# A change to a kernel

A Trainium2 kernel in raw Bass. Each change is traced through the code before it is run; then its result is given, and at the end why.

## The inputs

From the reference program:

~~~python
kernel_name = 'mk_adaln_attn_ffn_d1_seqx_r8_3fd736'
~~~

The reference program's inputs, by name, type and shape:

~~~text
x: float32 [4, 256, 256]
cond_2048: float32 [4, 256]
L0_cond_W_ih: float32 [256, 768]
L0_cond_W_hh: float32 [256, 768]
L0_cond_b_ih: float32 [768]
L0_cond_b_hh: float32 [768]
L0_attn_Wq: float32 [256, 2048]
L0_attn_bq: float32 [2048]
L0_attn_Wk: float32 [256, 2048]
L0_attn_bk: float32 [2048]
L0_attn_Wv: float32 [256, 2048]
L0_attn_bv: float32 [2048]
L0_attn_Wo: float32 [2048, 256]
L0_attn_bo: float32 [256]
L0_cond2_W_emb: float32 [256, 512]
L0_cond2_b_emb: float32 [512]
L0_cond2_g_norm: float32 [256]
L0_cond2_W_qkv: float32 [256, 768]
L0_cond2_g_q: float32 [16]
L0_cond2_g_k: float32 [16]
L0_cond2_W_out: float32 [256, 256]
L0_ffn_gate_w: float32 [16, 256]
L0_ffn_expert_gate_up: float32 [16, 352, 256]
L0_ffn_expert_down: float32 [16, 256, 176]
L0_ffn_shared_gate_up: float32 [1408, 256]
L0_ffn_shared_down: float32 [256, 704]
L0_ffn_shared_gate_vec: float32 [1, 256]
~~~

## The kernel

This version passes the check below. Parts that the changes do not touch are left out, as marked.

~~~python
from contextlib import ExitStack
import numpy as np
import concourse.bass as bass
from concourse import mybir
P = 128
F32 = mybir.dt.float32
F32R = mybir.dt.float32r
FP16 = mybir.dt.float16
ACT = mybir.ActivationFunctionType
ALU = mybir.AluOpType
AX = mybir.AxisListType
B, T, D = 4, 256, 256
J = D // P
NT = B * T
TILES = NT // P
HALF = 512
H2, DH2 = 16, 16
TC = T // P
# ... lines 19 to 22 left out
QB = T // H1
LEADING = 2 * QB
LATE = 2
class Count:
    def __init__(self, sem):
        self.sem, self.n = sem, 0
# ... lines 29 to 40 left out
def ahead(nc, stack, tag, shapes, sems, place=None):
    tensors = cut(place, shapes.values()) if place is not None else [
        stack.enter_context(nc.sbuf_tensor(f"{n}_{tag}", s, F32)) for n, s in shapes.items()]
    held = dict(zip(shapes, tensors))
    for name in sems:
        held[name] = stack.enter_context(nc.semaphore(f"{name}_{tag}"))
    return held
def gru_block(nc, dram, wq, gruT, QT, load_ahead):
    WS, HS = 32.0, 16.0
    GS = WS * HS
    with ExitStack() as ctx:
        def sb(name, shape, dt=F32):
            return ctx.enter_context(nc.sbuf_tensor(name, shape, dt))
        def sem(name):
            return ctx.enter_context(nc.semaphore(name))
# ... lines 56 to 67 left out
        bias = sb("bias_rows", [P, 4 * D], FP16)
        const = sb("const", [P, B * QB], FP16)
        condT = sb("condT", [P, J, B])
# ... lines 71 to 84 left out
        wq_one, wq_ready, g_one, g_ready = sem("wq_one"), sem("wq_ready"), sem("g_one"), sem("g_ready")
# ... lines 86 to 90 left out
        add, times = new_scan[:, 0:24], new_scan[:, 24:48]
# ... lines 92 to 348 left out
def attention_block(nc, dram, held, wq, gruT, QT, x1, load_ahead):
    scale = float(DH1) ** -0.5
    units = H1 * B
    with ExitStack() as ctx:
        def sb(name, shape, dt=F32):
            return ctx.enter_context(nc.sbuf_tensor(name, shape, dt))
        def sem(name):
            return ctx.enter_context(nc.semaphore(name))
        mask, ident, bo, wkv, wo = held["mask"], held["ident"], held["bo"], held["wkv"], held["wo"]
# ... lines 358 to 361 left out
        probs = sb("probs", [P, 2, 3 * P])
# ... lines 363 to 378 left out
        rsum = sb("rsum", [P, 2, TC])
        rinv = sb("rinv", [P, 2, TC])
# ... lines 381 to 391 left out
        qh_ready, s_psum, k_psum, v_psum, t_psum, o_psum, op_done = (sem(n) for n in (
            "qh_ready", "s_psum", "k_psum", "v_psum", "t_psum", "o_psum", "op_done"))
        k_ready, v_ready, pT_ready, oT_hi_ready, oT_ready = (sem(n) for n in (
            "k_ready", "v_ready", "pT_ready", "oT_hi_ready", "oT_ready"))
        max_ready, nmax_ready, exp_done, rinv_ready, p_ready, x1_ready = (sem(n) for n in (
            "max_ready", "nmax_ready", "exp_done", "rinv_ready", "p_ready", "x1_ready"))
# ... lines 398 to 447 left out
            def score_unit(par, b, bank):
                for tc in range(TC):
                    mm = pe.matmul(bank[:, tc * P:(2 * tc + 1) * P],
                                   qh[:, par, b, tc * P:(tc + 1) * P],
                                   kh[:, par, b, 0:(tc + 1) * P], start=True, stop=True)
                mm.then_inc(s_psum, 1)
# ... lines 454 to 533 left out
        def _(act):
# ... lines 535 to 559 left out
            def head(i, h, par, last):
                for b in range(B):
# ... lines 562 to 572 left out
                    nc.scalar.activation(oT_hi[:], OB[:, 0:T], ACT.Identity,
                                         bias=wo[:, par, D:D + 1]).then_inc(oT_hi_ready, 1)
            heads(act, head)
        @block.vector
        def _(dve):
# ... lines 578 to 591 left out
            def maxima(n, par, bank):
                dve.wait_ge(s_psum, n + 1)
                nc.vector.memset(waiter[:], 0.0)
                for tc in range(TC):
                    c = slice(tc * P, (2 * tc + 1) * P)
                    a = nc.vector.tensor_tensor_reduce(
                        out=logits[:, par, c], in0=bank[:, c], in1=mask[:, c], scale=scale,
                        scalar=-3.0e38, op0=ALU.add, op1=ALU.max, accum_out=rmax[:, par, tc:tc + 1])
                a.then_inc(max_ready, 1)
                dve.wait_ge(max_ready, n + 1)
                nc.vector.tensor_scalar(nmax[:, par, :], rmax[:, par, :], -1.0, None,
                                        ALU.mult).then_inc(nmax_ready, 1)
            def inverse(n, par):
                dve.wait_ge(exp_done, n + 1)
                nc.vector.reciprocal(rinv[:, par, :], rsum[:, par, :]).then_inc(rinv_ready, 1)
# ... lines 607 to 610 left out
            def head(i, h, par, last):
                for b in range(B):
# ... lines 613 to 616 left out
                    dve.wait_ge(t_psum, u + 1)
# ... lines 618 to 622 left out
                    nc.vector.scalar_tensor_tensor(out=oT_lo[:], in0=OB[:, 0:T],
                                                   scalar=wo[:, par, D:D + 1],
                                                   in1=oT_hi[:].bitcast(F32), op0=ALU.add,
                                                   op1=ALU.subtract).then_inc(oT_ready, 1)
# ... lines 627 to 637 left out
        def _(pool):
            def query(h, par):
                if isinstance(h, int):
                    src = QT[:, h + 2].rearrange("p b r c -> p b (r c)")
                else:
                    src = QT[:, bass.ds(h + 2, 1)].rearrange("p o b r c -> p (o b) (r c)")
                nc.gpsimd.tensor_copy(qh[:, par], src).then_inc(qh_ready, 1)
            def weights(n, par):
                pool.wait_ge(rinv_ready, n + 1)
# ... lines 647 to 652 left out
            def split(raw, hi, lo, loaded, count, written, n, done):
                pool.wait_ge(loaded, count)
                nc.gpsimd.tensor_tensor(waiter_p[:], raw[0:1, 0:1], raw[0:1, 0:1], ALU.add)
                nc.gpsimd.tensor_copy(hi, raw).then_inc(written, 1)
                pool.wait_ge(written, n)
                nc.gpsimd.tensor_tensor(lo, raw, hi.bitcast(F32), ALU.subtract).then_inc(done, 1)
# ... lines 659 to 668 left out
            def head(i, h, par, last):
                for b in range(B):
# ... lines 671 to 674 left out
                    if b == 2 and not isinstance(h, int):
                        split_key(par, 16 * i + 32, h + 2)
                    if b == 3 and not last:
                        split_out(1 - par, 16 * (i + par) + 16, h + 2)
# ... lines 679 to 706 stand in the diff
        ss = sb("ss", [P, TILES])
        rms = sb("rms", [P, TILES])
# ... lines 709 to 750 stand in the diff
        @block.tensor
        def _(pe):
# ... lines 753 to 916 stand in the diff
                                               accum_out=ss[:, i:i + 1]).then_inc(ss_ready, 1)
            dve.wait_ge(emb_act, 4)
            nc.vector.tensor_scalar(gain[:].rearrange("p j b -> p (j b)"),
                                    emb[:, 0:J, :].rearrange("p j b -> p (j b)"), 1.0, None,
                                    ALU.add).then_inc(gain_ready, 1)
            dve.wait_ge(gain_ready, 1)
            for j in range(J):
                a = nc.vector.tensor_scalar(gain[:, j, :], gain[:, j, :], gnorm[:, j:j + 1], None,
                                            ALU.mult)
            a.then_inc(gain_ready, 1)
            dve.wait_ge(rms_ready, 1)
            nc.vector.reciprocal(rstd[:], rms[:]).then_inc(rstd_ready, 1)
            dve.wait_ge(rstd_ready, 1)
# ... lines 930 to 1044 stand in the diff
def ffn_loads(sp, dram, a):
    sp.dma_start(a["gw"][:], dram["gw"]).then_inc(a["w_in"], 16)
    sp.dma_start(a["ident"][:], dram["ident"]).then_inc(a["w_in"], 16)
    sp.dma_start(a["wf"][:, 0], dram["wf"][0]).then_inc(a["wf_in0"], 16)
    sp.dma_start(a["wf"][:, 1], dram["wf"][1]).then_inc(a["wf_in1"], 16)
def ffn_block(nc, dram, held, x1, yT, out):
# ... lines 1051 to 1053 left out
    with ExitStack() as ctx:
        def sb(name, shape, dt=F32):
            return ctx.enter_context(nc.sbuf_tensor(name, shape, dt))
        def sem(name):
            return ctx.enter_context(nc.semaphore(name))
        gw, ident = held["gw"], held["ident"]
        wf = held["wf"]
# ... lines 1061 to 1066 left out
        mx = sb("mxr", [P, TILES])
# ... lines 1068 to 1089 left out
        w_in, wf_in = held["w_in"], (held["wf_in0"], held["wf_in1"])
        y_hi_ready, y_lo_ready = sem("y_hi_ready"), sem("y_lo_ready")
        lg_psum, chain, exps, cw_ready, ct_psum, ct_done, es_done = (sem(n) for n in (
# ... lines 1093 to 1100 left out
        t_psum, fin_ready, stored = (sem(n) for n in (
# ... lines 1102 to 1105 left out
        def _(sp):
# ... lines 1107 to 1111 left out
            out_rows = out.rearrange("(i p) d -> p i d", p=P)
# ... lines 1113 to 1118 left out
        def _(pe):
# ... lines 1120 to 1138 left out
            def product(dst, par, c0, hf, ready):
                n = 0
                for j in range(J):
                    cols = slice((c0 + j) * P, (c0 + j + 1) * P)
# ... lines 1143 to 1147 left out
            def summed(par, hf):
                for m in range(J):
                    cols = slice((4 + m) * P, (5 + m) * P)
# ... lines 1151 to 1282 left out
        def _(pool):
# ... lines 1284 to 1290 left out
            with pool.Fori(0, NCH // 2) as i:
                for par in range(2):
# ... lines 1293 to 1295 left out
                    nc.gpsimd.tensor_tensor(waiter[:], wf[0:1, par, 0:1], wf[0:1, par, 0:1], ALU.add)
                    for cols, written, ready in ((slice(0, 4 * P), hi_written, gu_ready),
# ... lines 1298 to 1303 left out
                        nc.gpsimd.tensor_tensor(w_lo[:, par, cols], wf[:, par, cols],
                                                w_hi[:, par, cols].bitcast(F32),
                                                ALU.subtract).then_inc(ready, 1)
def program(nc, dram, out):
    with ExitStack() as late:
        def sb(stack, name, shape):
            return stack.enter_context(nc.sbuf_tensor(name, shape, F32))
# ... lines 1311 to 1314 left out
        with ExitStack() as early:
            gruT = sb(early, "gruT", [P, J, B, LEADING + T])
            QT = sb(early, "QT", [P, 2 + H1, B, QB, H1])
# ... lines 1318 to 1321 left out
        yT = sb(late, "yT", [P, J, NT])
# ... lines 1323 to 1325 left out
def laid_out(x, cond_2048, L0_cond_W_ih, L0_cond_W_hh, L0_cond_b_ih, L0_cond_b_hh, **w):
    def rows_in(a):
        return np.ascontiguousarray(a.reshape(J, P, -1).transpose(1, 0, 2))
    def cols(a):
        return np.ascontiguousarray(a.reshape(-1, P).T)
    def heads_of(w):
        return w.reshape(J, P, H1, DH1).transpose(2, 1, 0, 3).reshape(H1, P, J * DH1)
    tri = np.where(np.tri(P, dtype=bool), 0.0, -1e30).astype(np.float32)
    d = {
# ... lines 1335 to 1348 left out
        "condT": rows_in(cond_2048.T), "ident": np.eye(P, dtype=np.float32),
    }
    def hidden(gu, shared):
        a = np.concatenate([gu.reshape(E * INTER, D), shared])
        return np.concatenate([a, np.zeros((NCH * P - HID, D), a.dtype)])
# ... lines 1354 to 1357 left out
    owner = np.minimum(np.arange(NCH * P) // INTER, E)
    owner[HID:] = -1
    rows = np.where(np.arange(P) < 64, np.arange(P) % 32, P)
    select = (owner[None, :] == rows[:, None]).astype(np.float32)
    d.update({
        "wemb": rows_in(w["L0_cond2_W_emb"]), "bemb": cols(w["L0_cond2_b_emb"]),
        "gnorm": cols(w["L0_cond2_g_norm"]), "wqkv": rows_in(w["L0_cond2_W_qkv"]),
# ... lines 1365 to 1371 stand in the diff
                              down.reshape(NCH, P, D),
                              select.reshape(P, NCH, P).transpose(1, 0, 2)], 2),
    })
    return {k: np.ascontiguousarray(a) for k, a in d.items()}
def kernel(**inputs):
    import concourse.bacc as bacc
    from concourse.bass_utils import run_bass_kernel_spmd
    arrays = laid_out(**{k: np.asarray(v) for k, v in inputs.items()})
    nc = bacc.Bacc("TRN2", target_bir_lowering=False, num_devices=1)
    dram = {n: nc.dram_tensor(f"in_{n}", a.shape, F32, kind="ExternalInput").ap()
            for n, a in arrays.items()}
    out = nc.dram_tensor("out", [NT, D], F32, kind="ExternalOutput").ap()
# ... lines 1384 to 1386 left out
~~~

## The check

Each version is built for the chip and then run in the instruction-level simulator with its race detector on. The run must end, and the outputs must be finite and agree with the reference within bounds. A version can fail by a data race, a semaphore race, a deadlock, NaN or inf, wrong values, a read of memory that it has not written, or a refusal by the build. The simulator fills memory that was never written with NaN and refuses most reads of bytes that still belong to an earlier tile.

## Change 1, to the kernel above

~~~diff
--- before.py
+++ after.py
@@ -679,28 +679,32 @@
                     if not (last and b == B - 1):
                         weights(u + 1, (b + 1) % 2)
             heads(pool, head)
-ADALN_LOADS = ("wemb", "bemb", "gnorm", "condT", "wqkv", "gqk", "wout", "ident", "parity")
+ADALN_LOADS = ("wemb", "bemb", "gnorm", "condT", "wqkv", "gqk", "wout", "ident")
 def adaln_buffers(nc, stack, place):
     return ahead(nc, stack, "adaln", {
         "wemb": [P, J, 2 * D], "bemb": [P, 4], "gnorm": [P, J], "condT": [P, J, B],
-        "wqkv": [P, J, 3 * D], "gqk": [P, 2 * D], "wout": [P, J, D], "ident": [P, P],
-        "parity": [P, 2]}, ("w_in",), place)
+        "wqkv": [P, J, 3 * D], "gqk": [P, 2 * D], "wout": [P, J, D], "ident": [P, P]},
+        ("w_in",), place)
 def adaln_loads(sp, dram, a):
     for name in ADALN_LOADS:
         sp.dma_start(a[name][:], dram[name]).then_inc(a["w_in"], 16)
 def adaln_block(nc, dram, held, x1, yT, load_ahead):
     eps, scale = 1e-6, float(DH2) ** -0.5
-    PAIRS = TILES * H2 // 2
-    RUN = 2 * TC + 1
-    LEAD, PPT = 3, H2 // 2
+    UNIT = 64.0
+    SLOT, WIDE = DH2, 4 * DH2
+    HP = H2 // 2
+    QUADS = B * H2 // 4
+    LEAD = 5
+    ROT = 5
     with ExitStack() as ctx:
         def sb(name, shape, dt=F32):
             return ctx.enter_context(nc.sbuf_tensor(name, shape, dt))
         def sem(name):
             return ctx.enter_context(nc.semaphore(name))
         wemb, bemb, gnorm, condT = held["wemb"], held["bemb"], held["gnorm"], held["condT"]
-        wqkv, gqk, wout = held["wqkv"], held["gqk"], held["wout"]
-        ident, parity = held["ident"], held["parity"]
+        wqkv, gqk, wout, ident = held["wqkv"], held["gqk"], held["wout"], held["ident"]
+        ident16 = sb("ident16", [P, P], FP16)
+        g_both = sb("g_both", [P, D])
         emb = sb("emb", [P, 4, B])
         gain = sb("gain", [P, J, B])
         epst = sb("epst", [P, 1])
@@ -709,42 +713,70 @@
         rstd = sb("rstd", [P, TILES])
         xn = sb("xn", [P, TILES, D])
         xnT = sb("xnT", [P, J, NT])
-        qk = sb("qk", [P, TILES, 2 * D])
+        qk = sb("qk", [P, 2, 2 * D])
         sq = sb("sq", [P, 2, 2 * D])
-        ss2 = sb("ss2", [P, TILES, 32])
-        rms2 = sb("rms2", [P, TILES, 32])
-        rstd2 = sb("rstd2", [P, TILES, 32])
-        v = sb("v", [P, TILES, H2 // 2, 2, 2, DH2])
-        qT_hi, qT_lo = (sb(f"qT_{part}", [P, J, NT], F32R) for part in ("hi", "lo"))
-        kT_hi, kT_lo = (sb(f"kT_{part}", [P, J, B, 2, T], F32R) for part in ("hi", "lo"))
-        mx = sb("mx", [P, 4, 2])
-        nmx = sb("nmx", [P, 4, 2])
-        rsum = sb("rsum2", [P, TILES, H2])
-        rinv = sb("rinv2", [P, TILES, H2])
-        probs = sb("probs2", [P, 4, 2, T])
-        pT = sb("pT", [P, 4, HALF])
+        ss2 = sb("ss2", [P, TILES, 2 * H2])
+        rms2 = sb("rms2", [P, TILES, 2 * H2])
+        rstd2 = sb("rstd2", [P, TILES, 2 * H2])
+        v = sb("v", [P, TILES, H2, 2 * DH2])
+        q_rows = sb("q_rows", [P, TILES, H2, WIDE], FP16)
+        k_rows = sb("k_rows", [P, TILES, H2, WIDE], FP16)
+        qT = sb("qT", [P, HP, NT], FP16)
+        kT = sb("kT", [P, HP, NT], FP16)
+        mx = sb("mx", [P, TILES, H2])
+        pT = sb("pT", [P, 2, 4, TC, T])
+        o_raw = sb("o_raw", [P, 2, T])
+        rinv = sb("rinv2", [P, 2, TC, 4])
+        o = sb("o", [P, TILES, D])
         oT = sb("oT2", [P, J, NT])
-        bk = [ctx.enter_context(nc.psum_tensor(f"cb{i}", [P, HALF], F32)) for i in range(8)]
+        bk = [ctx.enter_context(nc.psum_tensor(f"cb{i}", [P, HALF], F32)) for i in range(7)]
+        turn = ctx.enter_context(nc.psum_tensor("turn", [P, 2 * HALF], FP16))
         w_in = held["w_in"]
         emb_psum, emb_act, gain_ready = (sem(n) for n in ("emb_psum", "emb_act", "gain_ready"))
+        eps_ready, ident_ready, pads, g_ready = (sem(n) for n in (
+            "eps_ready", "ident_ready", "pads", "g_ready2"))
         ss_ready, rms_ready, rstd_ready, xn_ready = (sem(n) for n in (
             "ss_ready", "rms_ready", "rstd_ready", "xn_ready"))
-        xt_psum, xt_done, qk_psum, qk_done, v_psum, v_done = (sem(n) for n in (
-            "xt_psum", "xt_done", "qk_psum2", "qk_done", "v_psum2", "v_done"))
-        sq_ready, ss2_ready, rms2_ready, rstd2_ready, qn_dve, qn_pool, qn_part = (sem(n) for n in (
-            "sq_ready", "ss2_ready", "rms2_ready", "rstd2_ready", "qn_dve", "qn_pool", "qn_part"))
-        qn_part_pool = sem("qn_part_pool")
-        t_psum, tq_done, tk_done = sem("t_psum2"), sem("tq_done"), sem("tk_done")
-        tq_hi, tk_hi = sem("tq_hi"), sem("tk_hi")
-        sc_psum, mx_ready, nmx_ready, exp_done = (sem(n) for n in (
-            "sc_psum", "mx_ready", "nmx_ready", "exp_done2"))
-        tr_psum, pt_dve, pt_act, pv_done = (sem(n) for n in (
-            "tr_psum", "pt_dve", "pt_act", "pv_done"))
-        v_zero, rinv_ready, norm_done, ot_done, y_psum, y_done = (sem(n) for n in (
-            "v_zero", "rinv_ready2", "norm_done", "ot_done2", "y_psum", "y_done"))
+        xt_psum, xt_done, qk_psum, v_psum, v_done = (sem(n) for n in (
+            "xt_psum", "xt_done", "qk_psum2", "v_psum2", "v_done"))
+        sq_ready, ss2_ready, rms2_ready, rstd2_ready, qk_ready = (sem(n) for n in (
+            "sq_ready", "ss2_ready", "rms2_ready", "rstd2_ready", "qk_ready2"))
+        kg_ready, q_hi, k_hi, q_lo, k_lo = (sem(n) for n in ("kg_ready", "q_hi", "k_hi", "q_lo", "k_lo"))
+        qt_psum, qt_done, kt_psum, kt_done = (sem(n) for n in ("qt_psum", "qt_done", "kt_psum", "kt_done"))
+        sc_psum, mx_done, shift_hi, shift_lo = (sem(n) for n in (
+            "sc_psum", "mx_done", "shift_hi", "shift_lo"))
+        q2_psum, q2_done, ct_psum, exp_done = (sem(n) for n in (
+            "q2_psum", "q2_done", "ct_psum2", "exp_done2"))
+        pv_psum, raw_done, ot_psum, rinv_ready, norm_done = (sem(n) for n in (
+            "pv_psum", "raw_done", "ot_psum", "rinv_ready2", "norm_done"))
+        yo_psum, yo_done, y_psum, y_done = (sem(n) for n in ("yo_psum", "yo_done", "y_psum", "y_done"))
         block = ctx.enter_context(nc.Block())
         def tile_cols(i):
             return slice(i * P, (i + 1) * P)
+        def batch_cols(b):
+            return slice(b * T, (b + 1) * T)
+        def slots(rows, i):
+            return rows[:, i].rearrange("p h (s d) -> p h s d", d=DH2)
+        def heads_of(columns):
+            return columns.rearrange("p (h d) -> p h d", d=DH2)
+        score_units = [(i, q) for i in range(TILES) for q in range(H2 // 4)]
+        weight_units = [(b, hp) for b in range(B) for hp in range(HP)]
+        lead = 2 * LEAD
+        order = [("score", n) for n in range(lead)]
+        for g in range(QUADS):
+            for n in (2 * g, 2 * g + 1):
+                order.append(("weight", n))
+                if n + lead < len(score_units):
+                    order.append(("score", n + lead))
+        uses = [(kind, 2 * n + e) for kind, n in order for e in range(2)]
+        place = {use: n for n, use in enumerate(uses)}
+        def bank_of(kind, n):
+            return bk[place[kind, n] % ROT]
+        def freed(eng, kind, n):
+            at = place[kind, n] - ROT
+            if at >= 0:
+                kind, n = uses[at]
+                eng.wait_ge(mx_done if kind == "score" else exp_done, n + 1)
         @block.sync
         def _(sp):
             load_ahead(sp)
@@ -753,164 +785,233 @@
             pe.wait_ge(w_in, 16 * len(ADALN_LOADS))
             for m in range(4):
                 for j in range(J):
-                    mm = pe.matmul(bk[7][:, m * B:(m + 1) * B], wemb[:, j, m * P:(m + 1) * P],
+                    mm = pe.matmul(bk[6][:, m * B:(m + 1) * B], wemb[:, j, m * P:(m + 1) * P],
                                    condT[:, j, :], start=(j == 0), stop=(j == J - 1))
             mm.then_inc(emb_psum, 1)
             for n in range(B * J):
                 b, j = n // J, n % J
-                if n >= 4:
-                    pe.wait_ge(xt_done, n - 3)
+                if n >= 2:
+                    pe.wait_ge(xt_done, n - 1)
                 for tc in range(TC):
                     i = b * TC + tc
                     pe.wait_ge(xn_ready, i + 1)
-                    mm = pe.transpose(bk[n % 4][:, tile_cols(tc)], xn[:, i, j * P:(j + 1) * P],
+                    mm = pe.transpose(bk[n % 2][:, tile_cols(tc)], xn[:, i, j * P:(j + 1) * P],
                                       ident[:])
                 mm.then_inc(xt_psum, 1)
+            def rows_turned(rows, i, psum):
+                for hp in range(HP):
+                    mm = pe.transpose(turn[:, hp * P:(hp + 1) * P],
+                                      rows[:, i, 2 * hp:2 * hp + 2, :].rearrange("p h n -> p (h n)"),
+                                      ident16[:])
+                mm.then_inc(psum, 1)
             pe.wait_ge(emb_act, 4)
-            for step in range(TILES + RUN):
-                if step >= RUN and (step - RUN) % TC == 0:
-                    b = (step - RUN) // TC
-                    pe.wait_ge(xt_done, B * J)
-                    pe.wait_ge(qn_dve, b + 1)
-                    pe.wait_ge(qn_pool, b + 1)
-                    for n in range(2 * J):
-                        which, j = n // J, n % J
-                        if b >= 1:
-                            pe.wait_ge((tq_done, tk_done)[which], J * (b - 1) + j + 1)
-                        c0 = which * D + j * P
-                        for tc in range(TC):
-                            mm = pe.transpose(bk[n][:, tile_cols(tc)],
-                                              qk[:, b * TC + tc, c0:c0 + P], ident[:])
-                        mm.then_inc(t_psum, 1)
-                if step >= TILES:
-                    continue
-                i = step
-                pe.wait_ge(xt_done, J * (i // TC + 1))
-                if i >= 2:
-                    pe.wait_ge(qk_done, i - 1)
-                    pe.wait_ge(v_done, i - 1)
+            pe.wait_ge(ident_ready, 1)
+            for step in range(TILES + 2):
+                if step < TILES:
+                    i = step
+                    pe.wait_ge(xt_done, J * (i // TC + 1))
+                    if i >= 2:
+                        pe.wait_ge(qk_ready, i - 1)
+                    for j in range(J):
+                        mm = pe.matmul(bk[2 + i % 2][:], xnT[:, j, tile_cols(i)], wqkv[:, j, 0:2 * D],
+                                       start=(j == 0), stop=(j == J - 1))
+                    mm.then_inc(qk_psum, 1)
+                    if i >= 2:
+                        pe.wait_ge(v_done, i - 1)
+                    for j in range(J):
+                        mm = pe.matmul(bk[4 + i % 2][:, 0:D], xnT[:, j, tile_cols(i)],
+                                       wqkv[:, j, 2 * D:3 * D], start=(j == 0), stop=(j == J - 1))
+                    mm.then_inc(v_psum, 1)
+                if step >= 2:
+                    i = step - 2
+                    pe.wait_ge(pads, 3)
+                    pe.wait_ge(q_hi, i + 1)
+                    pe.wait_ge(q_lo, i + 1)
+                    if i:
+                        pe.wait_ge(kt_done, i)
+                    rows_turned(q_rows, i, qt_psum)
+                    pe.wait_ge(k_hi, i + 1)
+                    pe.wait_ge(k_lo, i + 1)
+                    pe.wait_ge(qt_done, i + 1)
+                    rows_turned(k_rows, i, kt_psum)
+            def score_unit(n):
+                i, q = score_units[n]
+                for e in range(2):
+                    freed(pe, "score", 2 * n + e)
+                for c in range(2):
+                    for e in range(2):
+                        rows = slice(64 * e, 64 * e + 64)
+                        mm = pe.matmul(bank_of("score", 2 * n + e)[:, c * T:(c + 1) * T],
+                                       qT[rows, 2 * q + c, tile_cols(i)],
+                                       kT[rows, 2 * q + c, batch_cols(i // TC)],
+                                       start=True, stop=True, tile_position=(64 * e, 0))
+                mm.then_inc(sc_psum, 1)
+            def weight_unit(n):
+                b, hp = weight_units[n]
+                for e in range(2):
+                    freed(pe, "weight", 2 * n + e)
+                for kc in range(TC):
+                    for e in range(2):
+                        rows = slice(64 * e, 64 * e + 64)
+                        mm = pe.matmul(bank_of("weight", 2 * n + e)[:, kc * T:(kc + 1) * T],
+                                       kT[rows, hp, tile_cols(b * TC + kc)],
+                                       qT[rows, hp, batch_cols(b)],
+                                       start=True, stop=True, tile_position=(64 * e, 0))
+                mm.then_inc(ct_psum, 1)
+            def values(g):
+                b, q = g // 4, g % 4
+                pe.wait_ge(exp_done, 4 * (g + 1))
+                if g >= 2:
+                    pe.wait_ge(norm_done, g - 1)
+                for kc in range(TC):
+                    for c in range(4):
+                        mm = pe.matmul(bk[5 + g % 2][32 * c:32 * c + 32, 0:T],
+                                       v[:, b * TC + kc, 4 * q + c, :], pT[:, g % 2, c, kc, :],
+                                       start=(kc == 0), stop=(kc == TC - 1),
+                                       tile_position=(0, 32 * c))
+                mm.then_inc(pv_psum, 1)
+            def out_turned(g):
+                pe.wait_ge(raw_done, g + 1)
+                for tc in range(TC):
+                    mm = pe.transpose(bk[5 + g % 2][:, T + tc * P:T + (tc + 1) * P],
+                                      o_raw[:, g % 2, tc * P:(tc + 1) * P], ident[:])
+                mm.then_inc(ot_psum, 1)
+            def queries_again(i):
+                pe.wait_ge(shift_lo, i + 1)
+                if i:
+                    pe.wait_ge(q2_done, i)
+                if i >= TC and i % TC == 0 and i // TC >= 2:
+                    pe.wait_ge(y_done, i // TC - 1)
+                rows_turned(q_rows, i, q2_psum)
+            turn32 = turn[:].bitcast(F32)
+            def batch_out(b):
+                pe.wait_ge(norm_done, 4 * (b + 1))
+                if b:
+                    pe.wait_ge(y_done, b)
+                pe.wait_ge(q2_done, min(TILES, TC * (b + 2)))
                 for j in range(J):
-                    mm = pe.matmul(bk[4 + i % 2][:], xnT[:, j, tile_cols(i)], wqkv[:, j, 0:2 * D],
-                                   start=(j == 0), stop=(j == J - 1))
-                mm.then_inc(qk_psum, 1)
-                for j in range(J):
-                    mm = pe.matmul(bk[6 + i % 2][:, 0:D], xnT[:, j, tile_cols(i)],
-                                   wqkv[:, j, 2 * D:3 * D], start=(j == 0), stop=(j == J - 1))
-                mm.then_inc(v_psum, 1)
-            pe.wait_ge(tq_done, J * B)
-            pe.wait_ge(tk_done, J * B)
-            def scores(n):
-                i, j, p = n // PPT, n // 4 % J, n % 4
-                rows = slice(32 * p, 32 * p + 32)
-                if n >= 4:
-                    pe.wait_ge(exp_done, n - 3)
-                for n, (q, k) in enumerate(((qT_hi, kT_hi), (qT_hi, kT_lo), (qT_lo, kT_hi))):
-                    mm = pe.matmul(bk[p][:], q[rows, j, tile_cols(i)],
-                                   k[rows, j, i // TC].rearrange("p e t -> p (e t)"),
-                                   start=(n == 0), stop=(n == 2), tile_position=(32 * p, 0))
-                mm.then_inc(sc_psum, 1)
-            def pv_pair(n):
-                i, g, p = n // PPT, n // 4, n % 4
-                pe.wait_ge((pt_dve, pt_act)[n % 2], n // 2 + 1)
-                if p == 0 and g >= 2:
-                    pe.wait_ge(ot_done, g - 1)
-                for k in range(2 * TC):
-                    e, sc = k // TC, k % TC
-                    mm = pe.matmul(bk[6 + g % 2][32 * p:32 * p + 32, 0:P],
-                                   v[:, (i // TC) * TC + sc, n % PPT, e].rearrange("p z d -> p (z d)"),
-                                   pT[:, n % 4, k * P:(k + 1) * P], start=(k == 0),
-                                   stop=(k == 2 * TC - 1), tile_position=(0, 32 * p))
-                mm.then_inc(pv_done, 1)
-            for n in range(LEAD):
-                scores(n)
+                    for tc in range(TC):
+                        mm = pe.transpose(turn32[:, j * T + tc * P:j * T + (tc + 1) * P],
+                                          o[:, b * TC + tc, j * P:(j + 1) * P], ident[:])
+                mm.then_inc(yo_psum, 1)
+            def batch_product(b):
+                pe.wait_ge(yo_done, b + 1)
+                for m in range(J):
+                    for j in range(J):
+                        mm = pe.matmul(turn32[:, m * T:(m + 1) * T], wout[:, j, m * P:(m + 1) * P],
+                                       oT[:, j, batch_cols(b)], start=(j == 0), stop=(j == J - 1))
+                mm.then_inc(y_psum, 1)
+            pe.wait_ge(qt_done, TILES)
+            pe.wait_ge(kt_done, TILES)
             pe.wait_ge(v_done, TILES)
-            for n in range(PAIRS):
-                if n % 2 == 0:
-                    for m in range(n + LEAD, min(n + LEAD + 2, PAIRS)):
-                        scores(m)
-                pe.wait_ge(norm_done, n + 1)
-                if n >= 2:
-                    pe.wait_ge((pt_dve, pt_act)[n % 2], n // 2)
-                for k in range(2 * TC):
-                    mm = pe.transpose(bk[4 + n % 2][:, k * P:(k + 1) * P],
-                                      probs[:, n % 4, k // TC, k % TC * P:(k % TC + 1) * P], ident[:])
-                mm.then_inc(tr_psum, 1)
-                if n >= 2:
-                    pv_pair(n - 2)
-            pv_pair(PAIRS - 2)
-            pv_pair(PAIRS - 1)
-            for n in range(4):
-                m, half = n % 2, n // 2
-                pe.wait_ge(ot_done, PAIRS // 8 * (half + 1))
-                for j in range(J):
-                    mm = pe.matmul(bk[4 + n][:], wout[:, j, m * P:(m + 1) * P],
-                                   oT[:, j, half * HALF:(half + 1) * HALF],
-                                   start=(j == 0), stop=(j == J - 1))
-                mm.then_inc(y_psum, 1)
-        def transposed(eng, n):
-            eng.wait_ge(tr_psum, n + 1)
-            if n >= 4:
-                eng.wait_ge(pv_done, n - 3)
-            if n % 2:
-                nc.scalar.activation(pT[:, n % 4, :], bk[4 + n % 2][:], ACT.Copy) \
-                    .then_inc(pt_act, 1)
-            else:
-                nc.vector.tensor_copy(pT[:, n % 4, :], bk[4 + n % 2][:]).then_inc(pt_dve, 1)
+            for n in range(lead):
+                score_unit(n)
+            for i in range(TC):
+                queries_again(i)
+            for g in range(QUADS):
+                b, q = g // 4, g % 4
+                if q == 0:
+                    pe.wait_ge(q2_done, TC * (b + 1))
+                for n in (2 * g, 2 * g + 1):
+                    weight_unit(n)
+                    if n + lead < len(score_units):
+                        score_unit(n + lead)
+                if g:
+                    values(g - 1)
+                if g >= 2:
+                    out_turned(g - 2)
+                if q >= 2 and b + 1 < B:
+                    queries_again(TC * (b + 1) + q - 2)
+                if q == 1 and b:
+                    batch_out(b - 1)
+                    batch_product(b - 1)
+            values(QUADS - 1)
+            out_turned(QUADS - 2)
+            out_turned(QUADS - 1)
+            batch_out(B - 1)
+            batch_product(B - 1)
         @block.scalar
         def _(act):
+            act.wait_ge(w_in, 16 * len(ADALN_LOADS))
+            nc.scalar.activation(ident16[:], ident[:], ACT.Copy).then_inc(ident_ready, 1)
             act.wait_ge(emb_psum, 1)
             for m in range(4):
-                nc.scalar.activation(emb[:, m, :], bk[7][:, m * B:(m + 1) * B], ACT.Identity,
+                nc.scalar.activation(emb[:, m, :], bk[6][:, m * B:(m + 1) * B], ACT.Identity,
                                      bias=bemb[:, m:m + 1]).then_inc(emb_act, 1)
-            act.wait_ge(ss_ready, TILES + 1)
+            act.wait_ge(eps_ready, 1)
+            act.wait_ge(ss_ready, TILES)
             nc.scalar.activation(rms[:], ss[:], ACT.Sqrt, bias=epst[:],
                                  scale=1.0 / D).then_inc(rms_ready, 1)
             act.wait_ge(gain_ready, 2)
             for n in range(B * J):
                 b, j = n // J, n % J
                 act.wait_ge(xt_psum, n + 1)
-                nc.scalar.activation(xnT[:, j, b * T:(b + 1) * T], bk[n % 4][:, 0:T], ACT.Identity,
+                nc.scalar.activation(xnT[:, j, batch_cols(b)], bk[n % 2][:, 0:T], ACT.Identity,
                                      bias=emb[:, J + j, b:b + 1],
                                      scale=gain[:, j, b:b + 1]).then_inc(xt_done, 1)
-            for step in range(TILES + RUN):
-                if step >= RUN and (step - RUN) % TC == 0:
-                    b = (step - RUN) // TC
-                    for j in range(J):
-                        act.wait_ge(t_psum, 2 * J * b + j + 1)
-                        nc.scalar.activation(qT_hi[:, j, b * T:(b + 1) * T], bk[j][:, 0:T],
-                                             ACT.Copy).then_inc(tq_hi, 1)
-                    for j in range(J):
-                        act.wait_ge(t_psum, 2 * J * b + J + j + 1)
-                        for e in range(2):
-                            a = nc.scalar.activation(kT_hi[:, j, b, e, :], bk[J + j][:, 0:T],
-                                                     ACT.Identity, scale=parity[:, e:e + 1])
-                        a.then_inc(tk_hi, 1)
+            def squares(i):
+                act.wait_ge(qk_psum, i + 1)
+                if i >= 2:
+                    act.wait_ge(ss2_ready, i - 1)
+                nc.scalar.activation(sq[:, i % 2, :], bk[2 + i % 2][:], ACT.Square).then_inc(sq_ready, 1)
+            squares(0)
+            for step in range(TILES + 2):
+                if 1 <= step <= TILES:
+                    i = step - 1
+                    act.wait_ge(qk_ready, i + 1)
+                    nc.scalar.activation(slots(q_rows, i)[:, :, 0::2, :],
+                                         heads_of(qk[:, i % 2, 0:D]).unsqueeze(2)
+                                         .to_broadcast([P, H2, 2, DH2]), ACT.Copy).then_inc(q_hi, 1)
                 if step < TILES:
-                    act.wait_ge(qk_psum, step + 1)
-                    nc.scalar.activation(qk[:, step, :], bk[4 + step % 2][:],
-                                         ACT.Copy).then_inc(qk_done, 1)
-                if step % TC == 0 and 0 < step <= TILES:
-                    rows = slice(step - TC, step)
-                    act.wait_ge(ss2_ready, step)
-                    nc.scalar.activation(rms2[:, rows, :], ss2[:, rows, :], ACT.Sqrt, bias=epst[:],
+                    i = step
+                    act.wait_ge(ss2_ready, i + 1)
+                    nc.scalar.activation(rms2[:, i, :], ss2[:, i, :], ACT.Sqrt, bias=epst[:],
                                          scale=1.0 / DH2).then_inc(rms2_ready, 1)
-            for n in range(PAIRS + LEAD):
-                if n >= LEAD and (n - LEAD) % 2:
-                    transposed(act, n - LEAD)
-                if n >= PAIRS:
-                    continue
-                act.wait_ge(nmx_ready, n + 1)
-                if n >= 4:
-                    act.wait_ge(tr_psum, n - 3)
-                for e in range(2):
-                    h = n % PPT * 2 + e
-                    a = nc.scalar.activation(probs[:, n % 4, e, :], bk[n % 4][:, e * T:(e + 1) * T],
-                                             ACT.Exp, bias=nmx[:, n % 4, e:e + 1], scale=scale,
-                                             accum_out=rsum[:, n // PPT, h:h + 1])
-                a.then_inc(exp_done, 1)
+                if 1 <= step <= TILES:
+                    i = step - 1
+                    act.wait_ge(kg_ready, i + 1)
+                    nc.scalar.activation(slots(k_rows, i)[:, :, 0:2, :],
+                                         heads_of(qk[:, i % 2, D:2 * D]).unsqueeze(2)
+                                         .to_broadcast([P, H2, 2, DH2]), ACT.Copy).then_inc(k_hi, 1)
+                if step + 1 < TILES:
+                    squares(step + 1)
+                if step >= 2:
+                    i = step - 2
+                    act.wait_ge(qt_psum, i + 1)
+                    nc.scalar.activation(qT[:, :, tile_cols(i)],
+                                         turn[:].rearrange("p (h t) -> p h t", h=HP),
+                                         ACT.Copy).then_inc(qt_done, 1)
+            def queries_again(i):
+                act.wait_ge(q2_psum, i + 1)
+                nc.scalar.activation(qT[:, :, tile_cols(i)],
+                                     turn[:].rearrange("p (h t) -> p h t", h=HP),
+                                     ACT.Copy).then_inc(q2_done, 1)
+            def raw(g):
+                act.wait_ge(pv_psum, g + 1)
+                if g >= 2:
+                    act.wait_ge(ot_psum, g - 1)
+                nc.scalar.activation(o_raw[:, g % 2, :], bk[5 + g % 2][:, 0:T],
+                                     ACT.Copy).then_inc(raw_done, 1)
+            for i in range(TC):
+                queries_again(i)
+            for g in range(QUADS):
+                b, q = g // 4, g % 4
+                if g >= 2:
+                    act.wait_ge(pv_psum, g - 1)
+                for n in (2 * g, 2 * g + 1):
+                    act.wait_ge(ct_psum, n + 1)
+                    for e in range(2):
+                        nc.scalar.activation(pT[:, g % 2, n % 2 * 2 + e].rearrange("p k t -> p (k t)"),
+                                             bank_of("weight", 2 * n + e)[:], ACT.Exp,
+                                             scale=scale).then_inc(exp_done, 1)
+                if g:
+                    raw(g - 1)
+                if q >= 2 and b + 1 < B:
+                    queries_again(TC * (b + 1) + q - 2)
+            raw(QUADS - 1)
         @block.vector
         def _(dve):
-            nc.vector.memset(epst[:], eps).then_inc(ss_ready, 1)
+            nc.vector.memset(epst[:], eps).then_inc(eps_ready, 1)
             for i in range(TILES):
                 nc.vector.tensor_tensor_reduce(out=xn[:, i, :], in0=x1[:, i, :], in1=x1[:, i, :],
                                                scale=1.0, scalar=0.0, op0=ALU.mult, op1=ALU.add,
@@ -930,115 +1031,102 @@
             for i in range(TILES):
                 nc.vector.tensor_scalar(xn[:, i, :], x1[:, i, :], rstd[:, i:i + 1], None,
                                         ALU.mult).then_inc(xn_ready, 1)
-            dve.wait_ge(v_zero, 1)
-            for step in range(TILES + RUN):
-                if step >= RUN and (step - RUN) % TC == 0:
-                    b = (step - RUN) // TC
-                    for j in range(J):
-                        cols = slice(b * T, (b + 1) * T)
-                        dve.wait_ge(tq_hi, J * b + j + 1)
-                        nc.vector.tensor_tensor(qT_lo[:, j, cols], bk[j][:, 0:T],
-                                                qT_hi[:, j, cols].bitcast(F32),
-                                                ALU.subtract).then_inc(tq_done, 1)
-                    for j in range(J):
-                        dve.wait_ge(tk_hi, J * b + j + 1)
-                        for e in range(2):
-                            a = nc.vector.scalar_tensor_tensor(
-                                out=kT_lo[:, j, b, e, :], in0=bk[J + j][:, 0:T],
-                                scalar=parity[:, e:e + 1], in1=kT_hi[:, j, b, e, :].bitcast(F32),
-                                op0=ALU.mult, op1=ALU.subtract)
-                        a.then_inc(tk_done, 1)
-                i = step
+            for step in range(TILES + 2):
                 if step < TILES:
+                    i = step
+                    dve.wait_ge(sq_ready, i + 1)
+                    nc.vector.tensor_reduce(ss2[:, i, :], heads_of(sq[:, i % 2]),
+                                            AX.X, ALU.add).then_inc(ss2_ready, 1)
                     dve.wait_ge(v_psum, i + 1)
-                    src = bk[6 + i % 2][:, 0:D].rearrange("p (n z d) -> p n z d", z=2, d=DH2)
-                    for e in range(2):
-                        a = nc.vector.tensor_copy(v[:, i, :, e, e, :], src[:, :, e, :])
-                    a.then_inc(v_done, 1)
-                normalised = step % TC == 0 and 0 < step <= TILES
-                if normalised:
-                    b, rows = step // TC - 1, slice(step - TC, step)
-                    dve.wait_ge(rms2_ready, b + 1)
-                    nc.vector.reciprocal(rstd2[:, rows, :], rms2[:, rows, :]) \
-                        .then_inc(rstd2_ready, 1)
-                if step < TILES:
-                    dve.wait_ge(sq_ready, i + 1)
-                    nc.vector.tensor_reduce(ss2[:, i, :],
-                                            sq[:, i % 2].rearrange("p (h d) -> p h d", d=DH2),
-                                            AX.X, ALU.add).then_inc(ss2_ready, 1)
-                if normalised:
-                    dve.wait_ge(rstd2_ready, b + 1)
-                    i = b * TC
-                    q3 = qk[:, i].rearrange("p (h d) -> p h d", d=DH2)
-                    nc.vector.tensor_tensor(q3, q3, rstd2[:, i, :].unsqueeze(2)
-                                            .to_broadcast([P, 32, DH2]),
-                                            ALU.mult).then_inc(qn_part, 1)
-                    dve.wait_ge(qn_part, b + 1)
-                    nc.vector.tensor_tensor(qk[:, i], qk[:, i], gqk[:], ALU.mult) \
-                        .then_inc(qn_dve, 1)
+                    nc.vector.tensor_copy(v[:, i, :, 0:DH2], heads_of(bk[4 + i % 2][:, 0:D])) \
+                        .then_inc(v_done, 1)
+                    dve.wait_ge(rms2_ready, i + 1)
+                    nc.vector.reciprocal(rstd2[:, i, :], rms2[:, i, :]).then_inc(rstd2_ready, 1)
+                    if i >= 2:
+                        dve.wait_ge(q_lo, i - 1)
+                        dve.wait_ge(k_lo, i - 1)
+                    dve.wait_ge(rstd2_ready, i + 1)
+                    nc.vector.tensor_tensor(heads_of(qk[:, i % 2]), heads_of(bk[2 + i % 2][:]),
+                                            rstd2[:, i, :].unsqueeze(2).to_broadcast([P, 2 * H2, DH2]),
+                                            ALU.mult).then_inc(qk_ready, 1)
+                if step >= 2:
+                    i = step - 2
+                    dve.wait_ge(kt_psum, i + 1)
+                    nc.vector.tensor_copy(kT[:, :, tile_cols(i)],
+                                          turn[:].rearrange("p (h t) -> p h t", h=HP)) \
+                        .then_inc(kt_done, 1)
             def maxima(n):
+                i, q = score_units[n]
                 dve.wait_ge(sc_psum, n + 1)
-                nc.vector.tensor_reduce(mx[:, n % 4, :], bk[n % 4][:].rearrange("p (e t) -> p e t", e=2),
-                                        AX.X, ALU.max).then_inc(mx_ready, 1)
-                dve.wait_ge(mx_ready, n + 1)
-                nc.vector.tensor_scalar(nmx[:, n % 4, :], mx[:, n % 4, :], -scale, None,
-                                        ALU.mult).then_inc(nmx_ready, 1)
-            def out_rows(g):
-                dve.wait_ge(pv_done, 4 * (g + 1))
-                nc.vector.tensor_copy(oT[:, g % J, tile_cols(g // J)],
-                                      bk[6 + g % 2][:, 0:P]).then_inc(ot_done, 1)
-            def inverse(n):
-                dve.wait_ge(exp_done, n + 1)
-                heads = slice(n % PPT * 2, n % PPT * 2 + 2)
-                nc.vector.reciprocal(rinv[:, n // PPT, heads],
-                                     rsum[:, n // PPT, heads]).then_inc(rinv_ready, 1)
-            for n in range(LEAD):
+                for e in range(2):
+                    nc.vector.tensor_reduce(mx[:, i, 4 * q + e:4 * q + e + 3:2],
+                                            bank_of("score", 2 * n + e)[:]
+                                            .rearrange("p (c t) -> p c t", c=2),
+                                            AX.X, ALU.max).then_inc(mx_done, 1)
+                if q == H2 // 4 - 1:
+                    hi, lo = q_rows[:, i, :, 3 * SLOT], q_rows[:, i, :, 3 * SLOT + 1]
+                    dve.wait_ge(mx_done, 2 * n + 2)
+                    nc.vector.tensor_scalar(hi, mx[:, i, :], -1.0 / UNIT, None,
+                                            ALU.mult).then_inc(shift_hi, 1)
+                    dve.wait_ge(shift_hi, i + 1)
+                    nc.vector.scalar_tensor_tensor(out=lo, in0=mx[:, i, :], scalar=-1.0 / UNIT, in1=hi,
+                                                   op0=ALU.mult, op1=ALU.subtract) \
+                        .then_inc(shift_lo, 1)
+            def normalise(g):
+                b, q = g // 4, g % 4
+                src = bk[5 + g % 2][:, T:2 * T].rearrange("p (t c d) -> p t c d", t=TC, c=4)
+                dve.wait_ge(ot_psum, g + 1)
+                nc.vector.reciprocal(rinv[:, g % 2], src[:, :, :, DH2]).then_inc(rinv_ready, 1)
+                dve.wait_ge(rinv_ready, g + 1)
+                nc.vector.tensor_tensor(
+                    o[:, b * TC:(b + 1) * TC, q * 4 * DH2:(q + 1) * 4 * DH2]
+                    .rearrange("p t (c d) -> p t c d", c=4), src[:, :, :, 0:DH2],
+                    rinv[:, g % 2].unsqueeze(3).to_broadcast([P, TC, 4, DH2]),
+                    ALU.mult).then_inc(norm_done, 1)
+            turn32 = turn[:].bitcast(F32)
+            def batch_out(b):
+                dve.wait_ge(yo_psum, b + 1)
+                nc.vector.tensor_copy(oT[:, :, batch_cols(b)],
+                                      turn32.rearrange("p (j t) -> p j t", j=J)).then_inc(yo_done, 1)
+                dve.wait_ge(y_psum, b + 1)
+                dve.wait_ge(yo_done, b + 1)
+                nc.vector.tensor_tensor(yT[:, :, batch_cols(b)],
+                                        turn32.rearrange("p (j t) -> p j t", j=J),
+                                        oT[:, :, batch_cols(b)], ALU.add).then_inc(y_done, 1)
+            for n in range(lead):
                 maxima(n)
-                if n:
-                    inverse(n - 1)
-            for n in range(PAIRS + 1):
-                if n % 2 == 1:
-                    transposed(dve, n - 1)
-                if n + LEAD < PAIRS:
-                    maxima(n + LEAD)
-                if n + LEAD - 1 < PAIRS:
-                    inverse(n + LEAD - 1)
-                if n % 4 == 2 and n > 4:
-                    out_rows(n // 4 - 1)
-            out_rows(PAIRS // 4 - 1)
-            for n in range(4):
-                m, half = n % 2, n // 2
-                dve.wait_ge(y_psum, n + 1)
-                nc.vector.tensor_tensor(yT[:, m, half * HALF:(half + 1) * HALF], bk[4 + n][:],
-                                        oT[:, m, half * HALF:(half + 1) * HALF],
-                                        ALU.add).then_inc(y_done, 1)
+            for g in range(QUADS):
+                b, q = g // 4, g % 4
+                if 2 * g + lead < len(score_units):
+                    maxima(2 * g + lead)
+                if g >= 2:
+                    normalise(g - 2)
+                if 2 * g + 1 + lead < len(score_units):
+                    maxima(2 * g + 1 + lead)
+                if q == 1 and b:
+                    batch_out(b - 1)
+            normalise(QUADS - 2)
+            normalise(QUADS - 1)
+            batch_out(B - 1)
         @block.gpsimd
         def _(pool):
-            nc.gpsimd.memset(v[:], 0.0).then_inc(v_zero, 1)
-            for step in range(TILES + 1):
-                i = step
-                if step < TILES:
-                    pool.wait_ge(qk_done, i + 1)
-                    if i >= 2:
-                        pool.wait_ge(ss2_ready, i - 1)
-                    nc.gpsimd.tensor_tensor(sq[:, i % 2], qk[:, i], qk[:, i],
-                                            ALU.mult).then_inc(sq_ready, 1)
-                if step % TC == 0 and step > 0:
-                    b, i = step // TC - 1, step - 1
-                    pool.wait_ge(rstd2_ready, b + 1)
-                    q3 = qk[:, i].rearrange("p (h d) -> p h d", d=DH2)
-                    nc.gpsimd.tensor_tensor(q3, q3, rstd2[:, i, :].unsqueeze(2)
-                                            .to_broadcast([P, 32, DH2]),
-                                            ALU.mult).then_inc(qn_part_pool, 1)
-                    pool.wait_ge(qn_part_pool, b + 1)
-                    nc.gpsimd.tensor_tensor(qk[:, i], qk[:, i], gqk[:], ALU.mult) \
-                        .then_inc(qn_pool, 1)
-            for n in range(PAIRS):
-                pool.wait_ge(rinv_ready, n + 1)
-                heads = slice(n % PPT * 2, n % PPT * 2 + 2)
-                nc.gpsimd.tensor_tensor(probs[:, n % 4], probs[:, n % 4],
-                                        rinv[:, n // PPT, heads].unsqueeze(2).to_broadcast([P, 2, T]),
-                                        ALU.mult).then_inc(norm_done, 1)
+            nc.gpsimd.memset(q_rows[:, :, :, 3 * SLOT:], 0.0).then_inc(pads, 1)
+            nc.gpsimd.memset(k_rows[:, :, :, 3 * SLOT:], UNIT).then_inc(pads, 1)
+            nc.gpsimd.memset(v[:, :, :, DH2:], 1.0).then_inc(pads, 1)
+            pool.wait_ge(w_in, 16 * len(ADALN_LOADS))
+            nc.gpsimd.tensor_tensor(g_both[:], gqk[:, 0:D], gqk[:, D:2 * D], ALU.mult).then_inc(g_ready, 1)
+            pool.wait_ge(g_ready, 1)
+            for i in range(TILES):
+                pool.wait_ge(qk_ready, i + 1)
+                nc.gpsimd.tensor_tensor(qk[:, i % 2, D:2 * D], qk[:, i % 2, D:2 * D], g_both[:],
+                                        ALU.mult).then_inc(kg_ready, 1)
+                pool.wait_ge(q_hi, i + 1)
+                nc.gpsimd.tensor_tensor(slots(q_rows, i)[:, :, 1, :], heads_of(qk[:, i % 2, 0:D]),
+                                        slots(q_rows, i)[:, :, 0, :], ALU.subtract).then_inc(q_lo, 1)
+                pool.wait_ge(kg_ready, i + 1)
+                pool.wait_ge(k_hi, i + 1)
+                nc.gpsimd.tensor_tensor(slots(k_rows, i)[:, :, 2, :], heads_of(qk[:, i % 2, D:2 * D]),
+                                        slots(k_rows, i)[:, :, 0, :], ALU.subtract).then_inc(k_lo, 1)
 def ffn_buffers(nc, stack):
     return ahead(nc, stack, "ffn", {"gw": [P, J, E + 1], "ident": [P, P], "wf": [P, 2, 7 * P]},
                  ("w_in", "wf_in0", "wf_in1"))
@@ -1365,7 +1453,6 @@
         "gqk": np.broadcast_to(np.concatenate([np.tile(w["L0_cond2_g_q"], H2),
                                                np.tile(w["L0_cond2_g_k"], H2)]), (P, 2 * D)),
         "wout": rows_in(w["L0_cond2_W_out"]),
-        "parity": (np.arange(P)[:, None] // DH2 % 2 == np.arange(2)).astype(np.float32),
         "gw": rows_in(np.concatenate([w["L0_ffn_gate_w"], w["L0_ffn_shared_gate_vec"]]).T),
         "wf": np.concatenate([in_chunks(hidden(gu[:, :INTER], sgu[:SHARED])),
                               in_chunks(hidden(gu[:, INTER:], sgu[SHARED:])),
~~~

### Trace

1. Hunks in order.
   - Header: drops `parity`; adds UNIT, SLOT, LEAD=5, ROT=5, `ident16`, `g_both`.
   - Buffers: `qk` shrinks to two slots; adds FP16 `q_rows`, `k_rows`, `qT`, `kT`, plus `o_raw`, `o`; `mx` and `pT` change shape. PSUM becomes `bk[0..6]` plus `turn`. Most semaphores are new.
   - Helpers: `order`, `place`, `bank_of` and `freed` rotate five banks.
   - PE: projections, row transposes into `turn`, scores, transposed scores, values, output.
   - ACT: `ident16`, embedding, squares, rms, FP16 high parts, `qT` copies, exp, raw.
   - DVE: reductions, `qk`, `kT` copies, maxima, shifts, normalise, output.
   - Pool: pads, `g_both`, key gain, low parts.
   - `laid_out`: drops `parity`.

2. Removed input. `parity` leaves ADALN_LOADS, the buffer list and `laid_out` together. Both new waits use `16 * len(ADALN_LOADS)`, now 128, and eight loads each add 16, so the count agrees.

3. PSUM capacity. Seven F32 banks of 512 columns plus `turn`, 1024 FP16 = 2048 bytes, make eight 2 KiB banks. Does FP16 in PSUM break a rule? The Trainium skill's PSUM page says transposes write the input dtype uncast. `q_rows`, `k_rows` and `ident16` are FP16, and each transpose writes 128 contiguous elements, an even run starting on a 4-byte boundary. ACT and DVE only read `turn`. Legal.

4. SBUF growth. The block's large tensors are about 143 KiB, against about 127 KiB before. The complete total cannot be formed because other allocations are left out. Nothing printed shows an overflow.

5. Unwritten bytes. Query slots 0 and 2 come from `q_hi`, slot 1 from `q_lo`, slot 3 from the zero pad. Key slots 0 and 1 come from `k_hi`, slot 2 from `k_lo`, slot 3 from the UNIT pad. `v` columns 16 to 31 are ones. PE waits `pads` 3, `q_hi`, `q_lo`, `k_hi` and `k_lo` before turning them. The product is hi·hi + lo·hi + hi·lo + 64·shift, as intended.

6. Projection loop by hand. PE, for step < 8, does the qk product for tile i = step and increments `qk_psum` once. For step >= 2 it then handles i = step - 2: `rows_turned(q_rows, i, qt_psum)`, waits on `k_hi` and `k_lo`, `pe.wait_ge(qt_done, i + 1)`, then `rows_turned(k_rows, i, kt_psum)`.
   - Step 0: `qk_psum` = 1.
   - Step 1: `qk_psum` = 2.
   - Step 2: needs `qk_ready` 1 and `v_done` 1; raises `qk_psum` to 3, turns q tile 0, raises `qt_psum` to 1, and must see `qt_done` >= 1 before going on.

7. ACT in the same loop. `squares(0)` runs before it.
   - Step 0: waits `ss2_ready` 1, writes rms 0, then `squares(1)` waits `qk_psum` 2, which PE step 1 supplies.
   - Step 1: waits `qk_ready` 1, writes `q_hi` 0, rms 1, `k_hi` 0, then `squares(2)` waits `qk_psum` 3, supplied by the product at the head of PE step 2.
   - Step 2: `q_hi` 1, rms 2, `k_hi` 1, then `if step + 1 < TILES: squares(step + 1)` calls `squares(3)`. Its first line is `act.wait_ge(qk_psum, i + 1)`, so it needs `qk_psum` >= 4. Only after that comes `if step >= 2:` with the copy that does `.then_inc(qt_done, 1)` for tile 0.

8. Can `qk_psum` reach 4 before that copy? The fourth increment belongs to the product of PE step 3. PE reaches step 3 only by passing `pe.wait_ge(qt_done, i + 1)` with i = 0 in step 2. The only printed `qt_done` increment is the ACT copy after `squares(3)`. ACT holds `qk_psum` >= 4, PE holds `qt_done` >= 1, and each supplies the other's need from a later instruction of its own stream. This is a cycle.

9. Could an earlier increment or reordering break it? `mm.then_inc(qk_psum, 1)` stands outside the j loop, so there is one per tile. `qt_done` starts at zero and no earlier code in this block raises it. The Trainium skill's architecture page gives each engine its own instruction stream and program counter, and its TensorE page confines reordering to LDWEIGHTS, with MATMULs in program order. The wait in PE step 2 precedes the product of step 3, so the cycle stands on every schedule.

10. Do all engines reach this point? Pool and DVE must supply what precedes it. DVE steps 0 and 1 give `qk_ready` 1 and 2 with no `kt_psum` wait. DVE step 2 supplies `ss2_ready` 3 after `squares(2)`, `v_done` 3, then after rms 2 waits `q_lo` 1 and `k_lo` 1, which Pool gives from `q_hi` 0 and `k_hi` 0. It then waits `kt_psum` 1, which PE never reaches. Pool tile 1 supplies `kg_ready` 2 for `k_hi` 1. The stop falls exactly at ACT `squares(3)`.

11. Score rotation, briefly. The two row tiles of a unit occupy consecutive `place` values, so their five-way rotation gives different banks. `freed` waits on the reader five uses back: `weight(0)`, place 20, waits for score use 15, whose maximum is in the lead loop. No second cycle appears: iteration g of weights relies on DVE and ACT work of iteration g - 1 or earlier in g.

12. `turn` in the later phase. `queries_again(4)` at g = 6 waits `y_done` 1, from the output of g = 5. `batch_out(0)` waits `q2_done` 4, supplied at g = 3. The orders agree. Values keep their four column groups in separate quadrants, so their `start` flags do not disturb each other.

13. Forecast. The first fault met is the certain PE–ACT cycle: PE step 2 waits for `qt_done` 1 while ACT step 2 waits for `qk_psum` 4. No output should be reached. The later parts show no earlier or more certain fault, and the unseen space total is a small remaining doubt.

Verdict before the run: it deadlocks (chance of passing: 3 in 100).

### Result

The version deadlocked.

~~~text
DeadlockException: Deadlock detected!
simulate(): machine quiescent with 26 timeline(s) still parked — deadlock:
  core 0 I-17936: parked on SemWait { wait: SyncWait { sync_type: semaphore, id: 202, ant_name: Some("qt_done"), wait_mode: sem_ge_imm, wait_value: Some(1), wait_reg: None }, receive_overhead_ns: 29 }
  core 0 I-18911: parked on SemWait { wait: SyncWait { sync_type: semaphore, id: 188, ant_name: Some("qk_psum2"), wait_mode: sem_ge_imm, wait_value: Some(4), wait_reg: None }, receive_overhead_ns: 4 }
  core 0 I-19201: parked on SemWait { wait: SyncWait { sync_type: semaphore, id: 203, ant_name: Some("kt_psum"), wait_mode: sem_ge_imm, wait_value: Some(1), wait_reg: None }, receive_overhead_ns: 7 }
[cut]
~~~

## Trying a fix

Steps 6 to 9 found this fault. The message parks one instruction on `qt_done` 1, which is PE step 2, and one on `qk_psum2` 4, which is `squares(3)` on ACT. `kt_psum` 1 is DVE waiting behind them. The rest is cut. The `qT` copy has to precede `squares(step + 1)`.

~~~diff
--- before.py
+++ after.py
@@ -974,6 +974,4 @@
                                          heads_of(qk[:, i % 2, D:2 * D]).unsqueeze(2)
                                          .to_broadcast([P, H2, 2, DH2]), ACT.Copy).then_inc(k_hi, 1)
-                if step + 1 < TILES:
-                    squares(step + 1)
                 if step >= 2:
                     i = step - 2
@@ -982,4 +980,6 @@
                                          turn[:].rearrange("p (h t) -> p h t", h=HP),
                                          ACT.Copy).then_inc(qt_done, 1)
+                if step + 1 < TILES:
+                    squares(step + 1)
             def queries_again(i):
                 act.wait_ge(q2_psum, i + 1)
~~~

The copy for tile 0 needs only `qt_psum` 1, which PE step 2 gives from high and low parts of tile 0 that ACT step 1 and Pool already supply. PE then reaches step 3 and raises `qk_psum` to 4 for `squares(3)`. DVE step 3 receives `sq_ready` 4 afterwards, so the order repeats. No count or space changes. The score, value and output phases have not run yet, and a race or wrong value hidden there is the main risk. Chance of passing: 80 in 100.

The patched version passed the check.

The pass confirms the reordering: ACT raises `qt_done` before it waits for the next tile's product, so the cycle is gone and the deadlock is cured. From step 2 on it gives up running `squares(step + 1)` ahead of the `qT` copy; the rest of the change stays. PE's wait on `qt_done` and the key turn could instead stand behind the next tile's product, which no run tested. The patched version was not run on a chip.

## Why change 1 failed

The rule is in the code, with the Trainium skill's architecture page: each engine has its own instruction stream and synchronizes only through semaphores, so two streams whose awaited increments lie behind each other's waits never move. Before the change the query and key transposes in PE's projection loop waited on the drains `tq_done` and `tk_done` of the previous batch, never on one of the same step. A chip would hang too: the debugging page names unsatisfiable semaphore waits as a cause.

The trace in hindsight. Steps 7 and 8 decided it, by setting the prefetch ahead of the copy in ACT's stream. Step 10 foresaw that DVE would park as well.

Step 4 does not count its two sides alike: "about 143 KiB, against about 127 KiB before". Leaving out the loaded tensors and `emb` to `rstd` on both sides, the new side is 146240 bytes (142.8 KiB) and the old side 131136 bytes, about 128 KiB; 127 KiB comes out only when the small `mx`, `nmx`, `rsum2` and `rinv2` are left out too. Nothing rested on it; the full total depends on left-out lines.

The other counts recheck: place 20 waits on the reader of use 15, and `queries_again(4)` falls at g = 6 after the output at g = 5. The patched version settles the doubts on space, the FP16 `turn` transposes, the bank rotation and the later `turn` order as far as the simulator check goes. The trace named no second fault, and the run showed none.

To carry over. When a change software-pipelines two engine streams, take the first trip where every stage is active and check that no prefetch wait (here for tile step + 1) stands before the increment the producer needs in order to issue that tile.
